# Transformer decoder layer with self-attention, cross-attention and top-two mixture-of-experts

A Trainium2 kernel in raw Bass, and a series of changes to it. Each change is traced through the code, then its result is given.

The kernel drives the engines by hand: sp issues plain loads and stores, pe multiplies and transposes, act applies exponentials, gelu and copies, dve does reductions, routing and planning, and pool issues the indirect transfers. After the two attention phases and normalisations, dve picks two experts per token and plans 39 slots of 128 rows: `plan_early` plans the first `EARLY` = 17 slots, and `plan_rest` plans the others once the last batch is routed. For each slot, pool gathers rows, pe turns them and multiplies by a w1 block that sp loads, act applies gelu, `expert_out` multiplies by the resident w2 block in `wexp`, and dve's `weigh` scales the result. Buffers and the PSUM banks of `hidden` and `expert_out` alternate by slot parity. Orders between engines come from counted semaphores and each engine's program order.

## The inputs

The reference program's inputs, by name, type and shape:

~~~text
x: float32 [4, 512, 256]
ctx_1024: float32 [4, 64, 256]
L0_attn_w_q: float32 [256, 256]
L0_attn_w_k: float32 [256, 256]
L0_attn_w_v: float32 [256, 256]
L0_attn_w_o: float32 [256, 256]
L0_xattn_wq: float32 [256, 256]
L0_xattn_bq: float32 [256]
L0_xattn_wk: float32 [256, 256]
L0_xattn_bk: float32 [256]
L0_xattn_wv: float32 [256, 256]
L0_xattn_bv: float32 [256]
L0_xattn_wo: float32 [256, 256]
L0_xattn_bo: float32 [256]
L0_ffn_router_w: float32 [8, 256]
L0_ffn_w1: float32 [8, 1024, 256]
L0_ffn_w2: float32 [8, 256, 1024]
~~~

## The kernel

This version passes the check below. Parts that the changes do not touch are left out, as marked.

~~~python
from contextlib import ExitStack
import concourse.bass as bass
from concourse import mybir
F32 = mybir.dt.float32
BF16 = mybir.dt.bfloat16
F32R = mybir.dt.float32r
I32 = mybir.dt.int32
U32 = mybir.dt.uint32
ALU = mybir.AluOpType
ACT = mybir.ActivationFunctionType
AX = mybir.AxisListType
P = 128
NB, S, D = 4, 512, 256
H, HD = 16, 16
SC = 64
T = NB * S
NT = T // P
QT = S // P
KD = D // P
NE, FF = 8, 1024
KF = FF // P
HG = 4
NU = H // HG
VW = 32
SCALE = HD ** -0.5
EPS = 1e-5
Q_PART = (0, 1, 2, 0, 1, 0)
K_PART = (0, 0, 0, 1, 1, 2)
Q_RUNS = ((0, 3), (3, 2), (5, 1))
STACK_LOADS = len(Q_RUNS) + len(K_PART)
ROWS = HD * len(Q_PART)
MROWS = ROWS + 3
M3W = 96
CAP = T // P
NSLOT = (2 * T) // P + NE - 1
PAD_BLOCK = NE * CAP
EARLY = 2 * (NB - 1) * S // P - NE + 1
assert EARLY * P <= 2 * (NB - 1) * S - NE * (P - 1) + P - 1
META_GROUPS = ((0, 1), (1, 4), (4, 8), (8, 12), (12, EARLY), (EARLY, 20), (20, 24), (24, 28), (28, 32), (32, 36), (36, NSLOT))
assert all(hi == lo for (_, hi), (lo, _) in zip(META_GROUPS, META_GROUPS[1:]))
NO_TOKEN = 2 * T
HB = H // 2
NHB = 2 * NB
NUN = NB * NU
KBUF = 4
MT = HG * (S // P)
Q_IN = {1: 4, 3: 5, 5: 6, 7: 7}
K_IN = {2: 4, 4: 5, 6: 6, 8: 7}
V_IN = {3: (2, 0), 4: (2, 1), 5: (3, 0), 6: (3, 1)}
QK_AT, V_AT, TURN_AT, FIRST_TURN_AT = 3, 11, 7, 2
# ... lines 51 to 65 left out
NP = H // 2
MAXW = 3 * H
E_ORDER = tuple((ph, b) for ph in range(2) for b in range(4))
E_AT = {part: n for n, part in enumerate(E_ORDER)}
X_ORDER = ((0, 0), (0, 1), (0, 2), (1, 0), (0, 3), (1, 1), (1, 2), (1, 3))
X_AT = {part: n for n, part in enumerate(X_ORDER)}
NE_TILES = 2 * NT
RING = {use: n for n, use in enumerate(ring_order())}
def decoder_layer(nc, x, xT, ctxT, wqT, wkT, wvT, woT, xwq, xbq, xwk, xbk, xwv, xbv, xwo, xbo,
                  rwT, w1T, w2T, out):
    ctx = ExitStack()
    KB = 1024
    BASE = 16512
    R_CONST = BASE
    R_Q = R_CONST + 11 * KB + 768
    R_K = R_Q + 64 * KB
    R_V = R_K + 64 * KB
    R_O = R_V + 16 * KB
    R_P = R_O + 32 * KB
    R_END = R_P + 20 * KB
    assert R_END <= nc.sbuf_usable_end, (R_END, nc.sbuf_usable_end)
    place = {}
    def sb(name, cols, dt, region, rows=P):
        width = cols * (2 if dt == BF16 else 4)
        at = place.get(region, region)
        place[region] = at + (width + 31) // 32 * 32
        return nc.alloc_sbuf_tensor_at(name, [rows, cols], dt, offset=at)
    def sem(name):
        return ctx.enter_context(nc.semaphore(name))
    def ds(start, n):
        return slice(start, start + n) if isinstance(start, int) else bass.ds(start, n)
    identf = sb("identf", P, F32, R_CONST)
# ... lines 98 to 130 left out
    ends = sb("ends", NE, F32, R_CONST, 1)
    wide = sb("wide", NSLOT * NE, F32, R_CONST, 1)
    wide2 = sb("wide2", NSLOT * NE, F32, R_CONST, 1)
    planf = [sb(f"planf{i}", NSLOT, F32, R_CONST, 1) for i in range(3)]
    plan = [sb(f"plan{i}", NSLOT, I32, R_CONST, 1) for i in range(2)]
    nmx = [sb(f"nmx{i}", HG * QT, F32, R_CONST) for i in range(2)]
    mres = [sb(f"mres{i}", HG * QT, F32, R_CONST) for i in range(2)]
    m3 = [sb(f"m3_{i}", M3W, BF16, R_CONST) for i in range(2)]
    mT = [sb(f"mT{i}", P, BF16, R_CONST, 3 * HG * QT) for i in range(2)]
    assert place[R_CONST] <= R_Q
    qst = sb("qst", NB * H * S, BF16, R_Q, MROWS)
    kst = sb("kst", KBUF * HB * S, BF16, R_K, MROWS)
    vall = sb("vall", NT * D, F32, R_V)
    W_REG = R_K + 32 * KB
    place[W_REG] = W_REG
    parts = [[sb(f"parts{i}{n}", 3 * S, BF16, W_REG) for n in "qk"] for i in range(2)]
    tmp = [[sb(f"tmp{i}{n}", S, F32, W_REG) for n in "qk"] for i in range(2)]
# ... lines 148 to 151 left out
    wk_p = sb("wk_p", KD * D, F32, W_REG)
    assert place[W_REG] <= R_K + 64 * KB
    place[R_Q] = R_Q + 48 * KB
    xTb = [sb(f"xTb{b}", KD * S, F32, R_Q) for b in range(NB)]
    assert place[R_Q] <= R_K
    oT = sb("oT", NB * NU * S, F32, R_O)
    probs = [sb(f"probs{i}", S, F32, R_P) for i in range(8)]
    vu = [sb(f"vu{i}", QT * HG * VW, F32, R_P) for i in range(2)]
    wn = D * KD
    place[R_V] = R_V
    xr = sb("xr", NT * D, F32, R_V)
    LATE = R_K + 32 * KB
    place[LATE] = LATE
    wo_s = sb("wo_s", wn, F32, LATE)
    xwq_s = sb("xwq_s", wn, F32, LATE)
    xwo_s = sb("xwo_s", wn, F32, LATE)
    bo_s = sb("bo_s", D, F32, LATE)
    rw_s = sb("rw_s", KD * NE, F32, LATE)
    bq_s = sb("bq_s", KD, F32, LATE)
    bk_s = sb("bk_s", KD, F32, LATE)
    bq4_s = sb("bq4_s", KD, F32, LATE)
    kept = place[LATE]
    xwk_s = sb("xwk_s", wn, F32, LATE)
    xwv_s = sb("xwv_s", wn, F32, LATE)
    ctx_s = sb("ctx_s", wn, F32, LATE)
    bv_s = sb("bv_s", D, F32, LATE)
    assert place[LATE] <= R_K + 48 * KB
    place[LATE] = kept
    ybuf2 = [sb(f"ybuf2_{i}", D, F32, LATE) for i in range(QT)]
    xTs2 = sb("xTs2", KD * S, F32, LATE)
    assert place[LATE] <= R_K + 48 * KB
    def at_expert(e, name, cols, dt, rows=P):
        return sb(name, cols, dt, R_Q + 8 * KB * e, rows)
    KW = NB * HB * SC
    place[R_K] = R_K
    for e in range(2, NE):
        place[R_Q + 8 * KB * e] = R_Q + 8 * KB * e
    k2h = [sb(f"k2h{m}", KW, F32R, R_K) for m in range(KD)]
    k2l = [sb("k2l0", KW, F32R, R_K), at_expert(5, "k2l1", KW, F32R)]
    v2bd = at_expert(2, "v2bd", NB * NP * 2 * VW, F32)
    v2all = at_expert(3, "v2all", NB * D, F32)
    q2t = at_expert(3, "q2t", KD * S, F32)
    qh = sb("qh", KD * S, F32R, R_K)
    ql = sb("ql", KD * S, F32R, R_K)
    assert place[R_K] <= LATE
    k2t = at_expert(4, "k2t", KD * NB * SC, F32)
    k2th = at_expert(4, "k2th", KD * NB * SC, F32R)
    k2tl = at_expert(4, "k2tl", KD * NB * SC, F32R)
    place[R_P] = R_P
    probs2 = [sb(f"probs2_{i}", S, F32, R_P) for i in range(NP)]
    nmx2 = sb("nmx2", H * QT, F32, R_P)
    mres2 = sb("mres2", H * QT, F32, R_P)
    m32 = sb("m32", QT * MAXW, BF16, R_P)
    mT2 = sb("mT2", S, BF16, R_P, MAXW)
    assert place[R_P] <= R_END
    Y_REG = R_K + 48 * KB
    osb = [sb(f"osb{i}", D, F32, Y_REG) for i in range(2)]
    o2 = [sb(f"o2_{i}", D, F32, Y_REG) for i in range(2)]
    ybuf = [[sb(f"ybuf{i}", D, F32, Y_REG) for i in range(QT)], ybuf2]
    xTs = [sb("xTs", KD * S, F32, Y_REG), xTs2]
    pick = sb("pick", NP * P, BF16, Y_REG, MAXW)
    mine = sb("mine", HB, F32, Y_REG)
    rec = [sb(f"rec{i}", H, F32, Y_REG) for i in range(2)]
    bst = [[sb(f"bst{ph}_{i}", 6, F32, Y_REG) for i in range(QT)] for ph in range(2)]
    mv = [sb(f"mv{ph}", 2 * QT, F32, Y_REG) for ph in range(2)]
    ve = [sb(f"ve{ph}", QT, F32, Y_REG) for ph in range(2)]
    nm = [sb(f"nm{ph}", QT, F32, Y_REG) for ph in range(2)]
    rstd = [sb(f"rstd{ph}", QT, F32, Y_REG) for ph in range(2)]
    nmr = [sb(f"nmr{ph}", QT, F32, Y_REG) for ph in range(2)]
    assert place[Y_REG] <= R_K + 64 * KB
    EW = KF * D
    place[R_Q] = R_Q
    wexp = sb("wexp", NE * EW, F32, R_Q)
    place[R_O] = R_O
    w1c = [sb(f"w1c{i}", KD * FF, F32, R_O) for i in range(2)]
    hidT = [sb(f"hidT{i}", FF, F32, R_O) for i in range(2)]
    xt = [sb(f"xt{i}", D, F32, R_O) for i in range(2)]
    xtT = [sb(f"xtT{i}", D, F32, R_O) for i in range(2)]
    yw = [sb(f"yw{i}", D, F32, R_O) for i in range(2)]
    mt = sb("mt", 2 * NSLOT, F32, R_O)
    fst = [sb(f"fst{i}", 6, F32, R_O) for i in range(NT)]
    fmv = sb("fmv", 2 * NT, F32, R_O)
    fve = sb("fve", NT, F32, R_O)
    fnm = sb("fnm", NT, F32, R_O)
    frs = sb("frs", NT, F32, R_O)
    fmr = sb("fmr", NT, F32, R_O)
    assert place[R_O] <= R_P
    ps = ctx.enter_context(nc.psum_tensor("ps", [P, 8, 512], F32))
    scr = [nc.dram_tensor(f"scr{n}", [NHB, 3, P, S], BF16).ap() for n in "qk"]
    x2d = nc.dram_tensor("x2d", [T, D], F32).ap()
    acc = nc.dram_tensor("acc", [T, D], F32).ap()
    metas = nc.dram_tensor("metas", [(PAD_BLOCK + 1) * P, 2], F32).ap()
# ... lines 244 to 277 left out
    s_m2r = sem("max2_scores_ready")
    s_m2f = sem("max2_scores_used")
    s_m2s = sem("max2_split_step")
    s_m2p = sem("max2_parts_ready")
    s_m2t = sem("max2_turned")
    s_m2c = sem("max2_copied")
    s_e2 = sem("scores2_ready")
    s_exp2 = sem("probs2_ready")
    s_pv2 = sem("pv2_done")
    s_oev2 = sem("o2_ready")
    s_xb = sem("bias_added")
    s_x2 = [sem("x2_stored"), sem("acc_stored")]
    s_x2l = [sem("x2_last_stored"), sem("acc_last_stored")]
    s_lg = sem("logits_ready")
    s_rx = sem("router_exp_ready")
    s_rt = sem("routing_step")
    s_pos = sem("positions_ready")
    s_slot = sem("slots_ready")
    s_disp = [sem(f"metas_scattered_{i}") for i in range(2)]
    s_cnt = sem("count_matmul_ready")
    s_plan = sem("plan_step")
    s_planned = sem("plan_ready")
    s_we = sem("expert_weights_loaded")
    s_mt = [sem(f"meta_loaded_{n}") for n in range(len(META_GROUPS))]
    s_g = [sem(f"x_gathered_{n}") for n in range(2)]
    s_tpx = sem("tile_x_turned")
    s_xtT = sem("tile_x_copied")
    s_mm1 = sem("hidden_ready")
    s_h = sem("gelu_ready")
    s_w1c = [sem(f"w1_loaded_{k}") for k in range(2)]
    s_mm2 = sem("expert_out_ready")
    s_yw = sem("weighted_out_ready")
    s_sc = sem("outputs_added")
    s_fin = [sem(f"sums_loaded_{b}") for b in range(NB)]
    s_fs = sem("final_stats")
    s_fa = sem("final_mean_var")
    s_fm = sem("final_shift_ready")
    s_fv = sem("final_var_eps")
    s_xt0 = sem("gather_buffers_cleared")
    s_fr = sem("final_rstd_ready")
    s_fn = sem("final_normed")
    s_fl = sem("final_normed_last")
# ... lines 320 to 339 left out
    s_vu = sem("v_unit_ready")
    def bank(n, k=1):
        return ps[:, n:n + k, :].rearrange("p a b -> p (a b)")
    FILLED = 21
    LG_STEP, SEL_STEP, POS_STEP, RT = 2, 17, 18, 21
    def slot_meta(t, c):
        return mt[:, 2 * t + c:2 * t + c + 1]
    block = ctx.enter_context(nc.Block())
    def ready(*use):
        return RING[use] + 1
    def ring_bank(*use):
        return RING[use] % 4
    def q_cols(w, h):
        return (w * HG + h) * S
    def k_cols(w, h):
        return (w * HG + h) % (KBUF * HB) * S
    def tiles_of(ph, b):
        return QT * E_AT[ph, b]
    def rows_of(ph, b):
        return QT * X_AT[ph, b]
    def router_bank(b):
        return 1 if b < NB - 1 else 7
    def ring2(i):
        return 6 - i % 2
    def third_part(engine, hb, qk):
        part = parts[hb % 2][qk]
        engine.tensor_tensor(part[:, 2 * S:3 * S], tmp[hb % 2][qk][:, :], part[:, S:2 * S],
                             ALU.subtract).then_inc(s_p3[hb % 2], 1)
    @block.sync
    def _(sp):
        def load_x(b):
            sp.dma_start(xTb[b][:, :].rearrange("p (k n) -> p k n", k=KD),
                         xT.rearrange("(k p) n -> p k n", p=P)[:, :, b * S:(b + 1) * S]).then_inc(s_xT[b], 16)
        def load_w(i, w_s, w):
            sp.dma_start(w_s[:, :].rearrange("p (k n) -> p k n", k=KD), w.rearrange("(k p) n -> p k n", p=P)).then_inc(s_w[i], 16)
# ... lines 375 to 382 left out
        def store_parts(hb):
            for qk in range(2):
                sp.wait_ge(s_p3[hb % 2], hb // 2 * 2 + qk + 1)
                sp.dma_start(scr[qk][hb].rearrange("r p t -> p r t"),
                             parts[hb % 2][qk][:, :].rearrange("p (r t) -> p r t", r=3)).then_inc(s_st[hb % 2][qk], 16)
# ... lines 388 to 406 left out
        def max_rows(w):
            sp.wait_ge(s_mfree, ready("turn", w))
            for r in range(3):
                sp.dma_start(qst[ROWS + r:ROWS + r + 1, q_cols(w, 0):q_cols(w + 1, 0)].rearrange("p (a t) -> p a t", t=P),
                             mT[w % 2][HG * QT * r:HG * QT * (r + 1), :]).then_inc(s_mrow[w % 2], 16)
# ... lines 412 to 432 left out
        def load_residual(b):
            sp.wait_ge(s_vu, 2 + NU * (b + 1))
            sl = slice(QT * b, QT * (b + 1))
            sp.dma_start(xr[:, :].rearrange("p (n d) -> p n d", d=D)[:, sl, :],
                         x.rearrange("(n p) d -> p n d", p=P)[:, sl, :]).then_inc(s_xr[b], 16)
# ... lines 438 to 447 left out
        load_residual(1)
        max_rows(NUN - 1)
        load_residual(2)
        load_residual(3)
        def load_expert(e):
            sp.dma_start(wexp[:, ds(e * EW, KF * D)].rearrange("p (k n) -> p k n", k=KF),
                         w2T[ds(e, 1)].rearrange("e (k p) n -> p (e k) n", p=P)).then_inc(s_we, 16)
        x_v = xr[:, :].rearrange("p (n d) -> p n d", d=D)
        def store_x2(b):
            sp.wait_ge(s_xn, rows_of(1, b) + QT)
            for k, dst in enumerate((x2d, acc)):
                sp.dma_start(dst.rearrange("(n p) d -> p n d", p=P)[:, QT * b:QT * (b + 1), :],
                             x_v[:, QT * b:QT * (b + 1), :]).then_inc((s_x2, s_x2l)[b == NB - 1][k], 16)
        sp.wait_ge(s_pv, NUN * QT)
        for e in (0, 1, 6, 7):
            load_expert(e)
        sp.wait_ge(s_k2h, KD)
        sp.wait_ge(s_k2l, KD)
        load_expert(4)
        store_x2(0)
        store_x2(1)
        sp.wait_ge(s_pv2, NU * NB)
        for e in (2, 3, 5):
            load_expert(e)
        store_x2(2)
        def load_w1(t, j):
            e = sp.value_load(plan[0][0:1, ds(t, 1)], min_val=0, max_val=NE - 1)
            if not (isinstance(t, int) and t < 2):
                sp.wait_ge(s_mm1, t - 1)
            sp.dma_start(w1c[j % 2][:, :].rearrange("p (k f) -> p k f", k=KD),
                         w1T[ds(e, 1)].rearrange("e (k p) f -> p (e k) f", p=P)).then_inc(s_w1c[j % 2], 16)
        sp.wait_ge(s_on, NE_TILES)
        sp.wait_ge(s_planned, 1)
        sp.wait_ge(s_disp[0], 16 * 2 * QT * 2)
        sp.wait_ge(s_disp[1], 16 * 2 * QT)
        def load_meta(t, group):
            row = sp.value_load(plan[1][0:1, ds(t, 1)], min_val=0, max_val=PAD_BLOCK * P)
            sp.dma_start(mt[:, 2 * t:2 * t + 2], metas[ds(row, P), :]).then_inc(s_mt[group], 16)
        def load_metas(group):
            for t in range(*META_GROUPS[group]):
                load_meta(t, group)
# ... lines 489 to 493 left out
        store_x2(NB - 1)
        for t in range(2, NSLOT):
            load_w1(t, t)
            for group, (lo, hi) in enumerate(META_GROUPS):
                if lo == EARLY and t == EARLY - 5:
                    sp.wait_ge(s_planned, 2)
                    sp.wait_ge(s_disp[1], 16 * 2 * QT * 2)
                if group > 2 and lo - 5 == t:
                    load_metas(group)
        sp.wait_ge(s_sc, 16 * NSLOT)
        acc_v, out_v = (a.rearrange("(n p) d -> p n d", p=P) for a in (acc, out))
        xr_v = xr[:, :].rearrange("p (n d) -> p n d", d=D)
        for b in range(NB):
            sp.dma_start(xr_v[:, QT * b:QT * (b + 1), :], acc_v[:, QT * b:QT * (b + 1), :]).then_inc(s_fin[b], 16)
        for b in range(NB):
            sp.wait_ge(*((s_fn, QT * (b + 1)) if b < NB - 1 else (s_fl, QT)))
            sp.dma_start(out_v[:, QT * b:QT * (b + 1), :], xr_v[:, QT * b:QT * (b + 1), :]).then_inc(s_out, 16)
        sp.wait_ge(s_out, 16 * NB)
    @block.gpsimd
    def _(pool):
# ... lines 514 to 527 left out
        pool.wait_ge(s_m3, 2)
        def copy(to, of, start=0):
            v = one[start:start + of.shape[0], :]
            for _ in of.shape[2:]:
                v = v.unsqueeze(1)
            return pool.tensor_tensor(to, of, v.to_broadcast(list(of.shape)), ALU.mult)
# ... lines 534 to 536 left out
        def split_rest(hb, qk):
            pool.wait_ge(s_p2, 2 * hb + qk + 1)
            third_part(pool, hb, qk)
# ... lines 540 to 553 left out
        def max_parts(w):
# ... lines 555 to 559 left out
            pool.wait_ge(s_msplit, 3 * w + 1)
            pool.tensor_tensor(rs[:, :], mx[:, :], out3[:, 0, :], ALU.subtract).then_inc(s_msplit, 1)
            pool.wait_ge(s_msplit, 3 * w + 2)
            copy(out3[:, 1, :], rs[:, :]).then_inc(s_msplit, 1)
            pool.wait_ge(s_msplit, 3 * w + 3)
            pool.tensor_tensor(out3[:, 2, :], rs[:, :], out3[:, 1, :], ALU.subtract).then_inc(s_m3, 1)
        for hb in range(1, 4):
            for qk in range(2):
# ... lines 568 to 579 left out
        def fill(ins):
            filled[0] += 1
            ins.then_inc(s_fill, 1)
# ... lines 583 to 623 left out
        def k2_blocks(out, part, m):
            pool.tensor_tensor(out[:, :].rearrange("p (b h k) -> p b h k", h=HB, k=SC),
                               part[:, m * NB * SC:(m + 1) * NB * SC].rearrange("p (b k) -> p b k", k=SC).unsqueeze(2)
                               .to_broadcast([P, NB, HB, SC]),
                               mine[:, :].unsqueeze(1).unsqueeze(3).to_broadcast([P, NB, HB, SC]), ALU.mult).then_inc(s_k2l, 1)
# ... lines 629 to 636 left out
        def add_bias(b):
            pool.wait_ge(s_tp3, 2 * X_AT[0, b] + 2)
            v = xr[:, b * QT * D:(b + 1) * QT * D].rearrange("p (t n) -> p t n", t=QT)
            pool.tensor_tensor(v, v, bo_s[:, :].unsqueeze(1).to_broadcast([P, QT, D]), ALU.add).then_inc(s_xb, 1)
        def scatter_metas(b, choices=(0, 1)):
            pool.wait_ge(s_slot, b + 1)
            for k in choices:
                for t in range(QT):
                    pool.indirect_dma_start(metas, bass.IndirectOffsetOnAxis(slot[b % 2][:, k * QT + t:k * QT + t + 1], 0),
                                            meta[k][:, 2 * (QT * b + t):2 * (QT * b + t + 1)], None).then_inc(s_disp[b % 2], 16)
        pool.wait_ge(s_late, 16 * 11)
        pool.wait_ge(s_padded, 16)
# ... lines 649 to 663 left out
        def known(t):
            return (NB - 1) * S if t < EARLY else T
        def checked(t):
            pool.reg_add(last_row, nothing, known(t) - 1)
            return dict(bounds_check=last_row, oob_is_err=False)
# ... lines 669 to 687 left out
        pool.wait_ge(s_xt0, 2)
        pool.wait_ge(s_x2[0], 16 * (NB - 1))
        pool.wait_ge(s_x2[1], 16 * (NB - 1))
        for t in range(3):
            gather(t)
        for t in range(NSLOT):
            if t + 3 == EARLY:
                for k in range(2):
                    pool.wait_ge(s_x2l[k], 16)
            if t + 3 < NSLOT:
                gather(t + 3)
# ... lines 699 to 708 left out
    def _(act):
        def part1(hb, qk):
            act.wait_ge(s_mready, ready("qk"[qk], hb))
            if hb >= 2:
                act.wait_ge(s_st[hb % 2][qk], 16 * (hb // 2))
            act.activation(parts[hb % 2][qk][:, 0:S], ps[:, ring_bank("qk"[qk], hb), :], ACT.Copy,
                           scale=SCALE if qk == 0 else 1.0).then_inc(s_p1, 1)
        def part2(hb, qk):
            act.wait_ge(s_mfree, ready("qk"[qk], hb))
            act.activation(parts[hb % 2][qk][:, S:2 * S], tmp[hb % 2][qk][:, :], ACT.Copy).then_inc(s_p2, 1)
        def copy_o2(ph, b, t):
            n = tiles_of(ph, b) + t
            act.wait_ge(s_tp2, n + 1)
            act.activation(o2[n % 2][:, :], ps[:, 2, 0:D], ACT.Copy).then_inc(s_o2, 1)
        FIRST_O2 = {9: 0, 11: 1, 13: 2, 15: 3}
        def exps(u):
# ... lines 725 to 746 left out
        def copy_xT(ph, b, pair):
# ... lines 748 to 752 left out
            act.activation(xTs[ph][:, :].rearrange("p (k t) -> p k t", k=KD)[:, :, 2 * P * pair:2 * P * (pair + 1)],
                           ps[:, 4, :].rearrange("p (k t) -> p k t", k=KD), ACT.Copy).then_inc(s_xTs, 1)
        def normalise(ph, b):
            act.wait_ge(s_rstd, E_AT[ph, b] + 1)
# ... lines 757 to 760 left out
        def q2_out(b, m):
            act.wait_ge(s_q2, KD * b + m + 1)
            act.wait_ge(s_ql, b)
            act.activation(q2t[:, m * S:(m + 1) * S], ps[:, ring2(m), :], ACT.Identity, bias=bq4_s[:, m:m + 1],
                           scale=SCALE).then_inc(s_q2t, 1)
        def q2_high(b):
            act.wait_ge(s_q2t, KD * (b + 1))
            act.activation(qh[:, :], q2t[:, :], ACT.Copy).then_inc(s_qh, 1)
        def exp2(b, p):
            act.wait_ge(s_e2, NP * b + p + 1)
            if b > 0:
                act.wait_ge(s_pv2, NU * (b - 1) + p // 2 + 1)
            act.activation(probs2[p][:, :], ps[:, ring2(p), :], ACT.Exp).then_inc(s_exp2, 1)
        def o2_out(b, g):
            act.wait_ge(s_pv2, NU * b + g + 1)
            act.activation(oT[:, (NU * b + g) * S:(NU * b + g + 1) * S], ps[:, 7, :], ACT.Copy).then_inc(s_oev2, 1)
        def router_exp(b):
            act.wait_ge(s_rt, RT * b + LG_STEP)
            act.activation(pr[:, :], lg[:, :], ACT.Exp).then_inc(s_rx, 1)
# ... lines 780 to 860 left out
        normalise(1, 3)
        def copy_xtT(t, j):
            act.wait_ge(s_tpx, t + 1)
            act.activation(xtT[j % 2][:, :], ps[:, 6, 0:D], ACT.Copy).then_inc(s_xtT, 1)
        copy_xtT(0, 0)
        copy_xT(1, 3, 0)
        copy_xT(1, 3, 1)
        copy_xtT(1, 1)
        router_exp(3)
        act.activation(ahead[:, 2:3], ahead[:, 1:2], ACT.Gelu)
        def gelu(t, j):
            act.wait_ge(s_mm1, t + 1)
            if not (isinstance(t, int) and t < 2):
                act.wait_ge(s_mm2, t - 1)
            act.activation(hidT[j % 2][:, :], bank(2 * (j % 2), 2), ACT.Gelu).then_inc(s_h, 1)
        gelu(0, 0)
        with act.Fori(0, NSLOT // 4) as i:
            for j in range(4):
                gelu(4 * i + j + 1, j + 1)
                copy_xtT(4 * i + j + 2, j + 2)
        for t in range(NSLOT // 4 * 4, NSLOT):
            if t + 1 < NSLOT:
                gelu(t + 1, t + 1)
            if t + 2 < NSLOT:
                copy_xtT(t + 2, t + 2)
        for n in range(NT - QT):
            act.wait_ge(s_fm, n // QT + 1)
            act.activation(xr[:, n * D:(n + 1) * D], xr[:, n * D:(n + 1) * D], ACT.Identity, bias=fmr[:, n:n + 1],
                           scale=frs[:, n:n + 1]).then_inc(s_fn, 1)
    @block.vector
    def _(dve):
        def rest_of_part1(hb, qk):
            dve.wait_ge(s_p1, 2 * hb + qk + 1)
            if hb >= 2:
                dve.wait_ge(s_p3[hb % 2], hb // 2 * 2)
            dve.scalar_tensor_tensor(
                out=tmp[hb % 2][qk][:, :], in0=ps[:, ring_bank("qk"[qk], hb), :],
                scalar=SCALE if qk == 0 else 1.0, in1=parts[hb % 2][qk][:, 0:S],
                op0=ALU.mult, op1=ALU.subtract).then_inc(s_mfree, 1)
        def v_out(b, i):
            dve.wait_ge(s_mready, ready("v", b, i))
            dve.tensor_copy(vall[:, (b * QT + 2 * i) * D:(b * QT + 2 * i + 2) * D],
                            ps[:, ring_bank("v", b, i), :]).then_inc(s_mfree, 1)
# ... lines 904 to 915 left out
        def unit_maxima(w):
            for k in range(MT):
# ... lines 918 to 922 left out
                if k == V_AT and w - 2 in V_IN:
                    v_out(*V_IN[w - 2])
                if w > 0 and k == (FIRST_TURN_AT if w == 1 else TURN_AT):
                    max_T(w - 1)
        for qk, (w_s, w_p) in enumerate(((wq_s, wq_p), (wk_s, wk_p))):
# ... lines 928 to 947 left out
        def context_v():
            dve.wait_ge(s_c, 1)
            dve.wait_ge(s_late, 16 * 11)
            dve.tensor_tensor(v2all[:, :].rearrange("p (b n) -> p b n", b=NB), bank(0, 2).rearrange("p (b n) -> p b n", b=NB),
                              bv_s[:, :].unsqueeze(1).to_broadcast([P, NB, D]), ALU.add).then_inc(s_v2, 1)
            dve.tensor_scalar(bq4_s[:, :], bq_s[:, :], SCALE, None, ALU.mult).then_inc(s_bq4, 1)
        def context_k():
# ... lines 955 to 960 left out
            dve.wait_ge(s_k2p, 1)
            dve.tensor_tensor(k2tl[:, :], k2t[:, :], k2th[:, :], ALU.subtract).then_inc(s_k2p, 1)
        def k2_high_blocks(m):
            dve.wait_ge(s_fill, FILLED)
# ... lines 965 to 987 left out
        def add_residual(ph, b, t):
            n, row = tiles_of(ph, b) + t, QT * b + t
            dve.wait_ge(s_op, n + 1)
            if t == 0:
                dve.wait_ge(*((s_xb, b + 1) if ph == 1 else (s_xr[b], 16)))
                if b > 0:
                    dve.wait_ge(s_xn, rows_of(ph, b - 1) + QT)
# ... lines 995 to 1017 left out
        def q2_low(b):
            dve.wait_ge(s_qh, b + 1)
            dve.tensor_tensor(ql[:, :], q2t[:, :], qh[:, :], ALU.subtract).then_inc(s_ql, 1)
        def row_max2(b, i):
            t, m = i // KD, i % KD
            dve.wait_ge(s_m2r, NP * b + i + 1)
            dve.tensor_reduce(nmx2[:, t * H + m * HB:t * H + (m + 1) * HB], ps[:, ring2(i), :].rearrange("p (h k) -> p h k", k=SC),
                              AX.X, ALU.max, negate=True).then_inc(s_m2f, 1)
        def max2_parts(b):
# ... lines 1027 to 1030 left out
            dve.wait_ge(s_m2s, 3 * b + 1)
            dve.tensor_tensor(mres2[:, :], nmx2[:, :], out3[:, :, 0], ALU.subtract).then_inc(s_m2s, 1)
            dve.wait_ge(s_m2s, 3 * b + 2)
            dve.tensor_copy(out3[:, :, 1], mres2[:, :]).then_inc(s_m2s, 1)
            dve.wait_ge(s_m2s, 3 * b + 3)
            dve.tensor_tensor(out3[:, :, 2], mres2[:, :], out3[:, :, 1], ALU.subtract).then_inc(s_m2p, 1)
        def max2_T(b):
            dve.wait_ge(s_m2t, b + 1)
            dve.wait_ge(s_exp2, NP * b)
            dve.tensor_copy(mT2[:, :], ps[:, 7, :].bitcast(BF16)[0:MAXW, 0:S]).then_inc(s_m2c, 1)
        def v3(t):
            return t[:, :].rearrange("p (t e) -> p t e", e=NE)
        def over_experts(v):
            return v.unsqueeze(2).to_broadcast([P, QT, NE])
        def over_tiles(v):
            return v.unsqueeze(1).to_broadcast([P, QT, NE])
        def choice(k):
            return top[:, k * QT * NE:(k + 1) * QT * NE].rearrange("p (t e) -> p t e", e=NE)
        done = [0]
        def step(ins):
            done[0] += 1
            ins.then_inc(s_rt, 1)
            dve.wait_ge(s_rt, done[0])
# ... lines 1054 to 1060 left out
        def probabilities(b):
            dve.wait_ge(s_rx, b + 1)
            step(dve.tensor_reduce(rsum[:, :], v3(pr), AX.X, ALU.add))
            step(dve.reciprocal(rsum[:, :], rsum[:, :]))
            step(dve.tensor_tensor(v3(pr), v3(pr), over_experts(rsum[:, :]), ALU.mult))
        def choose(b, k):
            weight = meta[k][:, :].rearrange("p (n c) -> p n c", c=2)[:, QT * b:QT * (b + 1), 1]
            step(dve.tensor_reduce(weight, v3(pr), AX.X, ALU.max))
            step(dve.tensor_tensor(v3(same), v3(pr), over_experts(weight), ALU.is_equal))
            step(dve.tensor_tensor(v3(same), v3(same), over_tiles(falling[:, :]), ALU.mult))
            step(dve.tensor_reduce(first[:, :], v3(same), AX.X, ALU.max))
            step(dve.tensor_tensor(choice(k), over_tiles(falling[:, :]), over_experts(first[:, :]), ALU.is_equal))
        def second_choice(b):
            step(dve.scalar_tensor_tensor(out=v3(pr), in0=choice(0), scalar=-2.0, in1=v3(pr), op0=ALU.mult, op1=ALU.add))
            choose(b, 1)
            step(dve.tensor_tensor(v3(sel), choice(0), choice(1), ALU.add))
            assert done[0] == RT * b + SEL_STEP
        def slots(b):
            dve.wait_ge(s_pos, b + 1)
            step(dve.tensor_tensor(v3(pos), ps[:, router_bank(b), 64:64 + QT * NE].rearrange("p (t e) -> p t e", e=NE),
                                   over_tiles(first_row[:, :]), ALU.add))
            assert done[0] == RT * b + POS_STEP
            step(dve.tensor_tensor(prod[:, :].rearrange("p (k a) -> p k a", k=2), top[:, :].rearrange("p (k a) -> p k a", k=2),
                                   pos[:, :].unsqueeze(1).to_broadcast([P, 2, QT * NE]), ALU.mult))
            if b >= 2:
                dve.wait_ge(s_disp[b % 2], 16 * 2 * QT * (b // 2))
            with nc.allow_low_precision(reason="row numbers are whole"):
                dve.tensor_reduce(slot[b % 2][:, :], prod[:, :].rearrange("p (a e) -> p a e", e=NE), AX.X, ALU.add).then_inc(s_slot, 1)
            step(dve.tensor_reduce(more[:, :], sel[:, :].rearrange("p (t e) -> p e t", e=NE), AX.X, ALU.add))
            step(dve.tensor_tensor(base[:, :], base[:, :], more[:, :], ALU.add))
            assert done[0] == RT * (b + 1)
        dve.wait_ge(s_fill, FILLED)
        planned = [0]
        def plan_step(ins):
            planned[0] += 1
            ins.then_inc(s_plan, 1)
            dve.wait_ge(s_plan, planned[0])
        w3 = wide[:, 0:NE * CAP].rearrange("p (e j) -> p e j", j=CAP)
        w2 = wide[:, 0:NE * NE].rearrange("p (e j) -> p e j", j=NE)
        def tiles_before(tiles):
            plan_step(dve.tensor_tensor(w2, upto[:, :].rearrange("p (e j) -> p e j", j=NE),
                                        tiles.unsqueeze(1).to_broadcast([1, NE, NE]), ALU.mult))
            plan_step(dve.tensor_reduce(ends[:, :], w2, AX.X, ALU.add))
        def slot_plan(lo, hi, skipped):
# ... lines 1105 to 1117 left out
            plan_step(dve.tensor_scalar(planf[2][:, 0:n], planf[1][:, 0:n], float(PAD_BLOCK), float(P), ALU.min, ALU.mult))
            dve.tensor_copy(plan[1][:, lo:hi], planf[2][:, 0:n]).then_inc(s_planned, 1)
        def plan_early():
            dve.wait_ge(s_cnt, 1)
# ... lines 1122 to 1131 left out
        def plan_rest():
            dve.wait_ge(s_cnt, 2)
            plan_step(dve.tensor_copy(cnt[:, :], ps[0:1, 7, 128:128 + NE]))
            plan_step(dve.tensor_tensor(w3, cnt[:, :].unsqueeze(2).to_broadcast([1, NE, CAP]),
                                        steps[:, :].unsqueeze(1).to_broadcast([1, NE, CAP]), ALU.is_gt))
            plan_step(dve.tensor_reduce(ntile[:, :], w3, AX.X, ALU.add))
            plan_step(dve.tensor_tensor(room[:, :], ntile[:, :], done_early[:, 0:NE], ALU.subtract))
            tiles_before(room[:, :])
            plan_step(dve.tensor_scalar(spare[:, :], ntile[:, :], -1.0, float(CAP), ALU.mult, ALU.add))
            plan_step(dve.tensor_tensor(spare[:, :], spare[:, :], done_early[:, 1:NE + 1], ALU.add))
            slot_plan(EARLY, NSLOT, done_early[:, 0:1])
        def stage(n):
# ... lines 1144 to 1187 left out
            if r is not None:
                slots(r)
            if e2 is not None:
                norm_o(1, e2, 3)
# ... lines 1192 to 1197 left out
        def last_cross():
# ... lines 1199 to 1219 left out
            second_choice(1)
            slots(1)
            router_logits(2)
            probabilities(2)
            choose(2, 0)
            second_choice(2)
        def last_end():
            norm_o(1, 3, 0)
            slots(2)
            norm_o(1, 3, 1)
            plan_early()
            norm_o(1, 3, 2)
            add_residual(1, 3, 0)
            norm_o(1, 3, 3)
            for t in range(1, QT):
                add_residual(1, 3, t)
        last_cross()
        last_end()
        router_logits(3)
        probabilities(3)
        choose(3, 0)
        second_choice(3)
        slots(3)
        def weigh(t):
            dve.wait_ge(s_mm2, t + 1)
            if t >= 2:
                dve.wait_ge(s_sc, 16 * (t - 1))
            dve.tensor_scalar(yw[t % 2][:, :], ps[:, 4 + t % 2, 0:D], slot_meta(t, 1), None, ALU.mult).then_inc(s_yw, 1)
        for group, (lo, hi) in enumerate(META_GROUPS):
            dve.wait_ge(s_mt[group], 16 * (hi - lo))
            for t in range(lo, hi):
                weigh(t)
                if t == 1:
                    plan_rest()
        for b in range(NB):
            tiles = range(QT * b, QT * (b + 1))
            sl = slice(QT * b, QT * (b + 1))
            dve.wait_ge(s_fin[b], 16)
            for n in tiles:
                dve.bn_stats(fst[n][:, :], xr[:, n * D:(n + 1) * D]).then_inc(s_fs, 1)
            dve.wait_ge(s_fs, QT * (b + 1))
            for n in tiles:
                dve.bn_aggr(fmv[:, 2 * n:2 * n + 2], fst[n][:, :]).then_inc(s_fa, 1)
            dve.wait_ge(s_fa, QT * (b + 1))
            mean, var = (fmv[:, :].rearrange("p (t c) -> p t c", c=2)[:, sl, c] for c in range(2))
            dve.tensor_scalar(fve[:, sl], var, EPS, None, ALU.add).then_inc(s_fv, 1)
            dve.tensor_scalar(fnm[:, sl], mean, -1.0, None, ALU.mult).then_inc(s_fv, 1)
# ... lines 1267 to 1271 left out
    def _(pe):
        def ring_free(*use):
            n = RING[use]
            if n >= 4:
                pe.wait_ge(s_mfree, n - 3)
# ... lines 1277 to 1347 left out
        def turn_o(ph, b, t):
            n = tiles_of(ph, b) + t
            if n >= 1:
                pe.wait_ge(s_on, n)
            pe.wait_ge(*((s_oev, NU * (b + 1) + 1) if ph == 0 else (s_oev2, NU * (b + 1))))
            for g in range(NU):
                at = (b * NU + g) * S + t * P
# ... lines 1355 to 1379 left out
        HALVES = (3, 4, 3, 3, 3)
        FIRST_END = {5: 0, 7: 1, 9: 2, 11: 3, 13: 4, 15: 5}
# ... lines 1382 to 1446 left out
        def max2_tile(b, i):
# ... lines 1448 to 1454 left out
            pe.matmul(ps[:, ring2(i), :], high, k2l[m][:, keys], start=False, stop=False)
            pe.matmul(ps[:, ring2(i), :], low, k2h[m][:, keys], start=False, stop=True).then_inc(s_m2r, 1)
        def max2_turn(b):
            pe.wait_ge(s_m2p, b + 1)
# ... lines 1459 to 1463 left out
        def exp2_tile(b, p):
# ... lines 1465 to 1473 left out
            pe.matmul(ps[:, ring2(p), :], k2l[m][:, at:at + P], high, start=False, stop=False)
            pe.matmul(ps[:, ring2(p), :], pick[:, p * P:(p + 1) * P], mT2[:, :], start=False, stop=True).then_inc(s_e2, 1)
        def pv2(b, g):
            pe.wait_ge(s_exp2, NP * b + 2 * g + 2)
# ... lines 1478 to 1483 left out
        def logits(b, tiles):
            pe.wait_ge(s_xTs, 2 * X_AT[1, b] + 2)
            if b > 0:
                pe.wait_ge(s_rt, RT * (b - 1) + POS_STEP)
            for t in tiles:
                for k in range(KD):
                    mm = pe.matmul(ps[:, router_bank(b), t * NE:(t + 1) * NE], xTs[1][:, k * S + t * P:k * S + (t + 1) * P],
                                   rw_s[:, k * NE:(k + 1) * NE], start=(k == 0), stop=(k == KD - 1))
            mm.then_inc(s_lg, 1)
        def positions(b):
            pe.wait_ge(s_rt, RT * b + SEL_STEP)
            at = 64
            pe.matmul(ps[:, router_bank(b), at:at + QT * NE], ltri[:, :], sel[:, :], start=True, stop=False)
            for t in range(QT - 1):
                pe.matmul(ps[:, router_bank(b), at + (t + 1) * NE:at + QT * NE].rearrange("p (t e) -> p t e", e=NE), onesb[:, :],
                          sel[:, t * NE:(t + 1) * NE].unsqueeze(1).to_broadcast([P, QT - 1 - t, NE]), start=False, stop=False)
            pe.matmul(ps[:, router_bank(b), at:at + QT * NE].rearrange("p (t e) -> p t e", e=NE), onesb[:, :],
                      base[:, :].unsqueeze(1).to_broadcast([P, QT, NE]), start=False, stop=True).then_inc(s_pos, 1)
        pe.wait_ge(s_fill, FILLED)
        pe.wait_ge(s_k2h, KD)
# ... lines 1504 to 1507 left out
            def e1_step(step):
                if e1 is not None:
                    end_step(0, e1, step)
            def e2_step(step):
                if e2 is not None:
                    end_step(1, e2, step)
# ... lines 1514 to 1602 left out
        def count(b, at, col):
            pe.wait_ge(s_rt, RT * (b + 1))
            pe.matmul(ps[:, at, col:col + NE], onesb[:, :], base[:, :], start=True, stop=True).then_inc(s_cnt, 1)
# ... lines 1606 to 1614 left out
        def turn_tile(t, j, turn):
            pe.wait_ge(s_g[j % 2], 16 * (turn + 1))
            if not (isinstance(t, int) and t == 0):
                pe.wait_ge(s_xtT, t)
            for k in range(KD):
                mm = pe.transpose(ps[:, 6, k * P:(k + 1) * P], xt[j % 2][:, k * P:(k + 1) * P], identf[:, :])
            mm.then_inc(s_tpx, 1)
        def hidden(t, j, turn):
            pe.wait_ge(s_w1c[j % 2], 16 * (turn + 1))
            pe.wait_ge(s_xtT, t + 1)
            if not (isinstance(t, int) and t < 2):
                pe.wait_ge(s_h, t - 1)
            for f in range(KF):
                for k in range(KD):
                    mm = pe.matmul(ps[:, 2 * (j % 2) + f // 4, f % 4 * P:(f % 4 + 1) * P],
                                   w1c[j % 2][:, k * FF + f * P:k * FF + (f + 1) * P], xtT[j % 2][:, k * P:(k + 1) * P],
                                   start=(k == 0), stop=(k == KD - 1))
            mm.then_inc(s_mm1, 1)
        def expert_out(t, j):
            e = pe.value_load(plan[0][0:1, ds(t, 1)], min_val=0, max_val=NE - 1)
            pe.wait_ge(s_h, t + 1)
            if not (isinstance(t, int) and t < 2):
                pe.wait_ge(s_yw, t - 1)
            for f in range(KF):
                mm = pe.matmul(ps[:, 4 + j % 2, 0:D], hidT[j % 2][:, f * P:(f + 1) * P],
                               wexp[:, ds(e * EW + f * D, D)], start=(f == 0), stop=(f == KF - 1))
            mm.then_inc(s_mm2, 1)
        def tile(t, j, i):
            last = isinstance(t, int)
            if not (last and t + 1 >= NSLOT):
                hidden(t + 1, j + 1, 2 * i + (j + 1) // 2)
            if not (last and t + 2 >= NSLOT):
                turn_tile(t + 2, j, 2 * i + j // 2 + 1)
            expert_out(t, j)
        pe.wait_ge(s_planned, 1)
        pe.wait_ge(s_y, NE_TILES)
        pe.wait_ge(s_o2, NE_TILES)
        turn_tile(0, 0, 0)
        turn_x(1, 3, 0)
        turn_x(1, 3, 1)
        pe.wait_ge(s_rt, RT * (NB - 1))
        hidden(0, 0, 0)
        turn_tile(1, 1, 0)
        logits(3, range(QT))
        hidden(1, 1, 0)
        pe.wait_ge(s_xTs, 2 * len(E_ORDER))
        pe.wait_ge(s_we, 16 * NE)
        expert_out(0, 0)
        turn_tile(2, 0, 1)
        positions(3)
        tile(1, 1, 0)
        count(3, 7, 128)
        for j in range(2, 4):
            tile(j, j, 0)
        with pe.Fori(1, EARLY // 4) as i:
            for j in range(4):
                tile(4 * i + j, j, i)
        pe.wait_ge(s_planned, 2)
        with pe.Fori(EARLY // 4, NSLOT // 4) as i:
            for j in range(4):
                tile(4 * i + j, j, i)
        for t in range(NSLOT // 4 * 4, NSLOT):
            tile(t, t % 4, t // 4)
    ctx.close()
def kernel(x, ctx_1024, L0_attn_w_q, L0_attn_w_k, L0_attn_w_v, L0_attn_w_o, L0_xattn_wq, L0_xattn_bq, L0_xattn_wk,
           L0_xattn_bk, L0_xattn_wv, L0_xattn_bv, L0_xattn_wo, L0_xattn_bo, L0_ffn_router_w, L0_ffn_w1, L0_ffn_w2):
    import numpy as np
    import concourse.bacc as bacc
    from concourse.bass_utils import run_bass_kernel_spmd
    x = np.asarray(x)
    rows = x.reshape(T, D)
# ... lines 1686 to 1694 left out
    arrays = {f"in_{n}": np.ascontiguousarray(a) for n, a in arrays.items()}
    nc = bacc.Bacc("TRN2", target_bir_lowering=False, num_devices=1)
    args = {n[3:]: nc.dram_tensor(n, a.shape, mybir.dt.from_np(a.dtype), kind="ExternalInput").ap()
            for n, a in arrays.items()}
    args["out"] = nc.dram_tensor("out_rows", [T, D], F32, kind="ExternalOutput").ap()
    decoder_layer(nc, **args)
    got = run_bass_kernel_spmd(nc, [arrays], core_ids=[0]).results[0]["out_rows"]
    return got.reshape(x.shape)
~~~

## The check

Each version is built for the chip and then run in the instruction-level simulator with its race detector on. The run must end, and the outputs must be finite and agree with the reference within bounds. A version can fail by a data race (a PSUM bank conflict among them), a semaphore race, a deadlock, NaN or inf, wrong values, a read of memory that it has not written, or a refusal by the build. The simulator fills memory that was never written with NaN and refuses most reads of bytes that still belong to an earlier tile.

## Change 1, to the kernel above

~~~diff
--- before.py
+++ after.py
@@ -182,6 +182,7 @@
     assert place[LATE] <= R_K + 48 * KB
     def at_expert(e, name, cols, dt, rows=P):
         return sb(name, cols, dt, R_Q + 8 * KB * e, rows)
+    EW = KF * D
     KW = NB * HB * SC
     place[R_K] = R_K
     for e in range(2, NE):
@@ -197,6 +198,13 @@
     k2t = at_expert(4, "k2t", KD * NB * SC, F32)
     k2th = at_expert(4, "k2th", KD * NB * SC, F32R)
     k2tl = at_expert(4, "k2tl", KD * NB * SC, F32R)
+    place[R_K], place[R_P] = R_K, R_P
+    w2h = [sb(f"w2h{i}", EW, F32R, R_K) for i in range(2)]
+    w2l = [sb(f"w2l{i}", EW, F32R, R_K) for i in range(2)]
+    assert place[R_K] <= LATE
+    hidh = [sb(f"hidh{i}", FF, F32R, R_P) for i in range(2)]
+    hidl = [sb(f"hidl{i}", FF, F32R, R_P) for i in range(2)]
+    assert place[R_P] <= R_END
     place[R_P] = R_P
     probs2 = [sb(f"probs2_{i}", S, F32, R_P) for i in range(NP)]
     nmx2 = sb("nmx2", H * QT, F32, R_P)
@@ -219,7 +227,6 @@
     rstd = [sb(f"rstd{ph}", QT, F32, Y_REG) for ph in range(2)]
     nmr = [sb(f"nmr{ph}", QT, F32, Y_REG) for ph in range(2)]
     assert place[Y_REG] <= R_K + 64 * KB
-    EW = KF * D
     place[R_Q] = R_Q
     wexp = sb("wexp", NE * EW, F32, R_Q)
     place[R_O] = R_O
@@ -304,6 +311,10 @@
     s_xtT = sem("tile_x_copied")
     s_mm1 = sem("hidden_ready")
     s_h = sem("gelu_ready")
+    s_hh = sem("gelu_high_ready")
+    s_hl = sem("gelu_low_ready")
+    s_wh = sem("w2_high_ready")
+    s_wl = sem("w2_low_ready")
     s_w1c = [sem(f"w1_loaded_{k}") for k in range(2)]
     s_mm2 = sem("expert_out_ready")
     s_yw = sem("weighted_out_ready")
@@ -871,18 +882,45 @@
         def gelu(t, j):
             act.wait_ge(s_mm1, t + 1)
             if not (isinstance(t, int) and t < 2):
+                act.wait_ge(s_hl, t - 1)
+            act.activation(hidT[j % 2][:, :], bank(2 * (j % 2), 2), ACT.Gelu).then_inc(s_h, 1)
+        def gelu_high(t, j):
+            act.wait_ge(s_h, t + 1)
+            if not (isinstance(t, int) and t < 2):
                 act.wait_ge(s_mm2, t - 1)
-            act.activation(hidT[j % 2][:, :], bank(2 * (j % 2), 2), ACT.Gelu).then_inc(s_h, 1)
+            act.activation(hidh[j % 2][:, :], hidT[j % 2][:, :], ACT.Copy).then_inc(s_hh, 1)
+        def w2_high(t, j):
+            e = act.value_load(plan[0][0:1, ds(t, 1)], min_val=0, max_val=NE - 1)
+            if not (isinstance(t, int) and t < 2):
+                act.wait_ge(s_mm2, t - 1)
+            act.activation(w2h[j % 2][:, :], wexp[:, ds(e * EW, EW)], ACT.Copy).then_inc(s_wh, 1)
+        act.wait_ge(s_planned, 1)
+        act.wait_ge(s_we, 16 * NE)
+        w2_high(0, 0)
         gelu(0, 0)
-        with act.Fori(0, NSLOT // 4) as i:
+        gelu_high(0, 0)
+        w2_high(1, 1)
+        def slot_front(t, j):
+            last = isinstance(t, int)
+            if not (last and t + 1 >= NSLOT):
+                gelu(t + 1, j + 1)
+            if not (last and t + 2 >= NSLOT):
+                copy_xtT(t + 2, j + 2)
+            if not (last and t + 1 >= NSLOT):
+                gelu_high(t + 1, j + 1)
+            if not (last and t + 2 >= NSLOT):
+                w2_high(t + 2, j + 2)
+        for t in range(4):
+            slot_front(t, t)
+        with act.Fori(1, EARLY // 4 - 1) as i:
             for j in range(4):
-                gelu(4 * i + j + 1, j + 1)
-                copy_xtT(4 * i + j + 2, j + 2)
+                slot_front(4 * i + j, j)
+        act.wait_ge(s_planned, 2)
+        with act.Fori(EARLY // 4 - 1, NSLOT // 4) as i:
+            for j in range(4):
+                slot_front(4 * i + j, j)
         for t in range(NSLOT // 4 * 4, NSLOT):
-            if t + 1 < NSLOT:
-                gelu(t + 1, t + 1)
-            if t + 2 < NSLOT:
-                copy_xtT(t + 2, t + 2)
+            slot_front(t, t)
         for n in range(NT - QT):
             act.wait_ge(s_fm, n // QT + 1)
             act.activation(xr[:, n * D:(n + 1) * D], xr[:, n * D:(n + 1) * D], ACT.Identity, bias=fmr[:, n:n + 1],
@@ -1239,18 +1277,37 @@
         probabilities(3)
         choose(3, 0)
         second_choice(3)
-        slots(3)
         def weigh(t):
             dve.wait_ge(s_mm2, t + 1)
             if t >= 2:
                 dve.wait_ge(s_sc, 16 * (t - 1))
             dve.tensor_scalar(yw[t % 2][:, :], ps[:, 4 + t % 2, 0:D], slot_meta(t, 1), None, ALU.mult).then_inc(s_yw, 1)
+        def gelu_low(t):
+            dve.wait_ge(s_hh, t + 1)
+            if t >= 2:
+                dve.wait_ge(s_mm2, t - 1)
+            dve.tensor_tensor(hidl[t % 2][:, :], hidT[t % 2][:, :], hidh[t % 2][:, :], ALU.subtract).then_inc(s_hl, 1)
+        def w2_low(t):
+            e = dve.value_load(plan[0][0:1, t:t + 1], min_val=0, max_val=NE - 1)
+            dve.wait_ge(s_wh, t + 1)
+            dve.tensor_tensor(w2l[t % 2][:, :], wexp[:, ds(e * EW, EW)], w2h[t % 2][:, :], ALU.subtract).then_inc(s_wl, 1)
+        dve.wait_ge(s_planned, 1)
+        w2_low(0)
+        gelu_low(0)
+        slots(3)
+        w2_low(1)
+        gelu_low(1)
         for group, (lo, hi) in enumerate(META_GROUPS):
             dve.wait_ge(s_mt[group], 16 * (hi - lo))
             for t in range(lo, hi):
                 weigh(t)
+                if t + 2 < NSLOT:
+                    w2_low(t + 2)
+                    gelu_low(t + 2)
                 if t == 1:
                     plan_rest()
+                if t + 2 == EARLY - 1:
+                    dve.wait_ge(s_planned, 2)
         for b in range(NB):
             tiles = range(QT * b, QT * (b + 1))
             sl = slice(QT * b, QT * (b + 1))
@@ -1658,7 +1715,6 @@
         logits(3, range(QT))
         hidden(1, 1, 0)
         pe.wait_ge(s_xTs, 2 * len(E_ORDER))
-        pe.wait_ge(s_we, 16 * NE)
         expert_out(0, 0)
         turn_tile(2, 0, 1)
         positions(3)
@@ -1666,11 +1722,7 @@
         count(3, 7, 128)
         for j in range(2, 4):
             tile(j, j, 0)
-        with pe.Fori(1, EARLY // 4) as i:
-            for j in range(4):
-                tile(4 * i + j, j, i)
-        pe.wait_ge(s_planned, 2)
-        with pe.Fori(EARLY // 4, NSLOT // 4) as i:
+        with pe.Fori(1, NSLOT // 4) as i:
             for j in range(4):
                 tile(4 * i + j, j, i)
         for t in range(NSLOT // 4 * 4, NSLOT):
~~~

The change adds high and low F32R copies of each gelu output and each slot's w2 block, made on act and dve, while `expert_out` keeps reading `hidT` and `wexp`, and some pe waits are dropped. Two things are to be checked: whether `gelu` rewrites `hidT` only after `expert_out` has read it, and whether `w2_high` rewrites `w2h` only after `w2_low` has read the earlier slot's block.

`expert_out(t - 2)` reads `hidT[t % 2]` and raises `s_mm2` to t - 1. `gelu(t)` itself no longer waits for `s_mm2`; in its place it waits for `s_hl` at t - 1, which covers `gelu_low(t - 2)`. On act, `slot_front(t - 2)` ends with `w2_high(t)`, which waits for `s_mm2` at t - 1, and `gelu(t)` comes after it in `slot_front(t - 1)`. The Trainium skill's page "PSUM — Partial Sum Buffer" states that ScalarE's queue is strict FIFO, so from t = 2 the rewrite follows the read.

`w2_high(2, 2)` writes `w2h[0]`, which `w2_low(0)` reads on dve. Its wait, `s_mm2` at 1, needs `expert_out(0, 0)`, which waits for `s_h` and reads `plan[0]`, `hidT` and `wexp`, not `w2h` or `w2l`. `w2_low(0)` reports on `s_wl`, and no line waits for `s_wl`. `gelu(1)` skips the `s_hl` wait because t < 2.

Act's furthest wait on dve is in `router_exp(3)`, `s_rt` at 3 * 21 + 2 = 65. Dve reaches `w2_low(0)` only after step 3 * 21 + 17 = 80. Nothing orders the write behind the read, so slot 2's block can replace slot 0's under the subtraction.

Verdict: it fails with a data race.

Result: the version failed with a data race.

~~~text
RaceCondition: Single-core race (core 0)
WRITE(w2h0_162) without proper synchronization with prior op READ(w2h0_162) which is DVE instruction #658, but this WRITE is only synchronized with DVE instructions through #642.
Prior Instruction I-5218 : DVE TensorTensor out=[dt.float32r@w2l0_164_set:[[2048, 128], [1, 2048]]] in=[dt.float32@wexp_213_set:R[DVE_tmp_5223][[16384, 128], [1, 2048]], dt.float32r@w2h0_162_set:[[2048, 128], [1, 2048]]] op=AluOpType.subtract  update:S[w2_low_ready]++1
Current Instruction I-3422 : ACT Activation out=[dt.float32r@w2h0_162_set:[[2048, 128], [1, 2048]]] in=[dt.float32@wexp_213_set:R[Activation_tmp_3420][[16384, 128], [1, 2048]], 0, 1, 0] func=ActivationFunctionType.Copy  update:S[w2_high_ready]++1
~~~

## Change 2, to the kernel above

~~~diff
--- before.py
+++ after.py
@@ -182,6 +182,7 @@
     assert place[LATE] <= R_K + 48 * KB
     def at_expert(e, name, cols, dt, rows=P):
         return sb(name, cols, dt, R_Q + 8 * KB * e, rows)
+    EW = KF * D
     KW = NB * HB * SC
     place[R_K] = R_K
     for e in range(2, NE):
@@ -197,6 +198,13 @@
     k2t = at_expert(4, "k2t", KD * NB * SC, F32)
     k2th = at_expert(4, "k2th", KD * NB * SC, F32R)
     k2tl = at_expert(4, "k2tl", KD * NB * SC, F32R)
+    place[R_K], place[R_P] = R_K, R_P
+    w2h = [sb(f"w2h{i}", EW, F32R, R_K) for i in range(2)]
+    w2l = [sb(f"w2l{i}", EW, F32R, R_K) for i in range(2)]
+    assert place[R_K] <= LATE
+    hidh = [sb(f"hidh{i}", FF, F32R, R_P) for i in range(2)]
+    hidl = [sb(f"hidl{i}", FF, F32R, R_P) for i in range(2)]
+    assert place[R_P] <= R_END
     place[R_P] = R_P
     probs2 = [sb(f"probs2_{i}", S, F32, R_P) for i in range(NP)]
     nmx2 = sb("nmx2", H * QT, F32, R_P)
@@ -219,7 +227,6 @@
     rstd = [sb(f"rstd{ph}", QT, F32, Y_REG) for ph in range(2)]
     nmr = [sb(f"nmr{ph}", QT, F32, Y_REG) for ph in range(2)]
     assert place[Y_REG] <= R_K + 64 * KB
-    EW = KF * D
     place[R_Q] = R_Q
     wexp = sb("wexp", NE * EW, F32, R_Q)
     place[R_O] = R_O
@@ -304,6 +311,10 @@
     s_xtT = sem("tile_x_copied")
     s_mm1 = sem("hidden_ready")
     s_h = sem("gelu_ready")
+    s_hh = sem("gelu_high_ready")
+    s_hl = sem("gelu_low_ready")
+    s_wh = sem("w2_high_ready")
+    s_wl = sem("w2_low_ready")
     s_w1c = [sem(f"w1_loaded_{k}") for k in range(2)]
     s_mm2 = sem("expert_out_ready")
     s_yw = sem("weighted_out_ready")
@@ -871,18 +882,45 @@
         def gelu(t, j):
             act.wait_ge(s_mm1, t + 1)
             if not (isinstance(t, int) and t < 2):
+                act.wait_ge(s_hl, t - 1)
+            act.activation(hidT[j % 2][:, :], bank(2 * (j % 2), 2), ACT.Gelu).then_inc(s_h, 1)
+        def gelu_high(t, j):
+            act.wait_ge(s_h, t + 1)
+            if not (isinstance(t, int) and t < 2):
                 act.wait_ge(s_mm2, t - 1)
-            act.activation(hidT[j % 2][:, :], bank(2 * (j % 2), 2), ACT.Gelu).then_inc(s_h, 1)
+            act.activation(hidh[j % 2][:, :], hidT[j % 2][:, :], ACT.Copy).then_inc(s_hh, 1)
+        def w2_high(t, j):
+            e = act.value_load(plan[0][0:1, ds(t, 1)], min_val=0, max_val=NE - 1)
+            if not (isinstance(t, int) and t < 2):
+                act.wait_ge(s_mm2, t - 1)
+            act.activation(w2h[j % 2][:, :], wexp[:, ds(e * EW, EW)], ACT.Copy).then_inc(s_wh, 1)
+        act.wait_ge(s_planned, 1)
+        act.wait_ge(s_we, 16 * NE)
+        w2_high(0, 0)
         gelu(0, 0)
-        with act.Fori(0, NSLOT // 4) as i:
+        gelu_high(0, 0)
+        w2_high(1, 1)
+        def slot_front(t, j):
+            last = isinstance(t, int)
+            if not (last and t + 1 >= NSLOT):
+                gelu(t + 1, j + 1)
+            if not (last and t + 2 >= NSLOT):
+                copy_xtT(t + 2, j + 2)
+            if not (last and t + 1 >= NSLOT):
+                gelu_high(t + 1, j + 1)
+            if not (last and t + 2 >= NSLOT):
+                w2_high(t + 2, j + 2)
+        for t in range(4):
+            slot_front(t, t)
+        with act.Fori(1, EARLY // 4 - 1) as i:
             for j in range(4):
-                gelu(4 * i + j + 1, j + 1)
-                copy_xtT(4 * i + j + 2, j + 2)
+                slot_front(4 * i + j, j)
+        act.wait_ge(s_planned, 2)
+        with act.Fori(EARLY // 4 - 1, NSLOT // 4) as i:
+            for j in range(4):
+                slot_front(4 * i + j, j)
         for t in range(NSLOT // 4 * 4, NSLOT):
-            if t + 1 < NSLOT:
-                gelu(t + 1, t + 1)
-            if t + 2 < NSLOT:
-                copy_xtT(t + 2, t + 2)
+            slot_front(t, t)
         for n in range(NT - QT):
             act.wait_ge(s_fm, n // QT + 1)
             act.activation(xr[:, n * D:(n + 1) * D], xr[:, n * D:(n + 1) * D], ACT.Identity, bias=fmr[:, n:n + 1],
@@ -1239,18 +1277,36 @@
         probabilities(3)
         choose(3, 0)
         second_choice(3)
-        slots(3)
         def weigh(t):
             dve.wait_ge(s_mm2, t + 1)
             if t >= 2:
                 dve.wait_ge(s_sc, 16 * (t - 1))
             dve.tensor_scalar(yw[t % 2][:, :], ps[:, 4 + t % 2, 0:D], slot_meta(t, 1), None, ALU.mult).then_inc(s_yw, 1)
+        def gelu_low(t):
+            dve.wait_ge(s_hh, t + 1)
+            if t >= 2:
+                dve.wait_ge(s_mm2, t - 1)
+            dve.tensor_tensor(hidl[t % 2][:, :], hidT[t % 2][:, :], hidh[t % 2][:, :], ALU.subtract).then_inc(s_hl, 1)
+        def w2_low(t):
+            e = dve.value_load(plan[0][0:1, t:t + 1], min_val=0, max_val=NE - 1)
+            dve.wait_ge(s_wh, t + 1)
+            dve.tensor_tensor(w2l[t % 2][:, :], wexp[:, ds(e * EW, EW)], w2h[t % 2][:, :], ALU.subtract).then_inc(s_wl, 1)
+        w2_low(0)
+        gelu_low(0)
+        slots(3)
+        w2_low(1)
+        gelu_low(1)
         for group, (lo, hi) in enumerate(META_GROUPS):
             dve.wait_ge(s_mt[group], 16 * (hi - lo))
             for t in range(lo, hi):
                 weigh(t)
+                if t + 2 < NSLOT:
+                    w2_low(t + 2)
+                    gelu_low(t + 2)
                 if t == 1:
                     plan_rest()
+                if t + 2 == EARLY - 1:
+                    dve.wait_ge(s_planned, 2)
         for b in range(NB):
             tiles = range(QT * b, QT * (b + 1))
             sl = slice(QT * b, QT * (b + 1))
@@ -1658,7 +1714,6 @@
         logits(3, range(QT))
         hidden(1, 1, 0)
         pe.wait_ge(s_xTs, 2 * len(E_ORDER))
-        pe.wait_ge(s_we, 16 * NE)
         expert_out(0, 0)
         turn_tile(2, 0, 1)
         positions(3)
@@ -1666,11 +1721,7 @@
         count(3, 7, 128)
         for j in range(2, 4):
             tile(j, j, 0)
-        with pe.Fori(1, EARLY // 4) as i:
-            for j in range(4):
-                tile(4 * i + j, j, i)
-        pe.wait_ge(s_planned, 2)
-        with pe.Fori(EARLY // 4, NSLOT // 4) as i:
+        with pe.Fori(1, NSLOT // 4) as i:
             for j in range(4):
                 tile(4 * i + j, j, i)
         for t in range(NSLOT // 4 * 4, NSLOT):
~~~

The change has act and dve build `hidh`, `hidl`, `w2h` and `w2l` for each slot, moves `slots(3)` later, and drops two pe waits, with `expert_out` left as it was. Two things are to be checked: whether every `w2_high` write to `w2h` follows the `w2_low` read of that buffer's previous contents, and whether `w2_low(0)` loads `plan[0]` only after its write has completed.

`w2h` has two buffers, so `w2_high(2, 2)` writes the `w2h[0]` that `w2_low(0)` subtracts from `wexp` on dve. The only guard in `w2_high` is `act.wait_ge(s_mm2, t - 1)`, here 1, raised by `expert_out(0, 0)`. That function waits for `s_h` at 1, which is act's own gelu, and never touches `w2h` or `w2l`. The count that would mark the read as finished, `s_wl`, has an increment and no wait. Before `w2_high(2, 2)`, act has run `gelu(1)` without the `s_hl` wait, and its furthest wait on dve is `s_rt` at 65 in `router_exp(3)`. Fifteen further steps, to 80, precede `w2_low(0)`. The write and the read are unordered: this is a data race on `w2h[0]`.

The load of `plan[0]` is safe. Pe passes `pe.wait_ge(s_planned, 1)` before `turn_tile(0, 0, 0)`; act's `copy_xtT(0, 0)` waits for that turn through `s_tpx` and precedes `router_exp(3)`; dve's `probabilities(3)` waits for `s_rx` at 4. `w2_low(0)` stands behind that wait. The race on `w2h[0]` remains.

Verdict: it fails with a data race.

Result: the version failed with a data race.

~~~text
RaceCondition: Single-core race (core 0)
WRITE(w2h0_162) without proper synchronization with prior op READ(w2h0_162) which is DVE instruction #658, but this WRITE is only synchronized with DVE instructions through #642.
Prior Instruction I-5217 : DVE TensorTensor out=[dt.float32r@w2l0_164_set:[[2048, 128], [1, 2048]]] in=[dt.float32@wexp_213_set:R[DVE_tmp_5222][[16384, 128], [1, 2048]], dt.float32r@w2h0_162_set:[[2048, 128], [1, 2048]]] op=AluOpType.subtract  update:S[w2_low_ready]++1
Current Instruction I-3422 : ACT Activation out=[dt.float32r@w2h0_162_set:[[2048, 128], [1, 2048]]] in=[dt.float32@wexp_213_set:R[Activation_tmp_3420][[16384, 128], [1, 2048]], 0, 1, 0] func=ActivationFunctionType.Copy  update:S[w2_high_ready]++1
~~~

## Change 3, to the kernel above

~~~diff
--- before.py
+++ after.py
@@ -1658,7 +1658,6 @@
         logits(3, range(QT))
         hidden(1, 1, 0)
         pe.wait_ge(s_xTs, 2 * len(E_ORDER))
-        pe.wait_ge(s_we, 16 * NE)
         expert_out(0, 0)
         turn_tile(2, 0, 1)
         positions(3)
@@ -1666,11 +1665,7 @@
         count(3, 7, 128)
         for j in range(2, 4):
             tile(j, j, 0)
-        with pe.Fori(1, EARLY // 4) as i:
-            for j in range(4):
-                tile(4 * i + j, j, i)
-        pe.wait_ge(s_planned, 2)
-        with pe.Fori(EARLY // 4, NSLOT // 4) as i:
+        with pe.Fori(1, NSLOT // 4) as i:
             for j in range(4):
                 tile(4 * i + j, j, i)
         for t in range(NSLOT // 4 * 4, NSLOT):
~~~

The change removes pe's waits on `s_we` and on the second count of `s_planned`, and joins the two `Fori` loops over `tile` into one. Two things are to be checked: whether all expert weights in `wexp` have landed before `expert_out` reads them, and whether the later entries of `plan[0]` are written before `expert_out` loads them.

All eight `load_expert` calls stand in sp's stream ahead of the definition of `load_w1`, so every w1 load is issued after them. Both kinds have 128 as slowest dimension on each side, so each runs on all 16 DMA engines. The Trainium skill's page "DMA: Bandwidth & Descriptors" states that an engine's semaphore increment lands only after every earlier write from that engine. `hidden(0, 0, 0)` waits for `s_w1c[0]` at 16, and `load_w1(2, 2)` cannot add to it before `s_mm1` is 1. Those 16 are one from each engine, so `wexp` is complete before `expert_out(0, 0)`.

Entries of `plan[0]` from `EARLY` = 17 belong to the second count of `s_planned`. Sp waits for that count at t = 12, after `load_w1(12, 12)`, so its own loads of `plan[0]` from slot 13 come after it. Pe's `tile` for slot 12 calls `hidden` for slot 13, which waits for `s_w1c[1]` at 112, the seventh odd load. `expert_out` first needs entry 17 five tiles later.

`Fori(1, 9)` runs i = 1 to 8, tiles 4 to 35, which the two ranges 1 to 4 and 4 to 9 also ran.

Verdict: it passes the check.

Result: the version passed the check.
